# A change to a kernel

A Trainium2 kernel in Tile for eight cores. Each change is traced through the code before it is run; then its result is given, and at the end why.

## The inputs

From the reference program:

~~~python
kernel_name = 'mk_xattn_ffn_d1_seqx_r8_f3c8b1'
~~~

The reference program's inputs, by name, type and shape, before any split over the cores:

~~~text
x: bfloat16 [64, 64, 256]
ctx_2048: bfloat16 [64, 64, 256]
L0_xattn_Wq: bfloat16 [64, 64]
L0_xattn_bq: bfloat16 [64]
L0_xattn_Wk: bfloat16 [64, 64]
L0_xattn_bk: bfloat16 [64]
L0_xattn_Wv: bfloat16 [64, 64]
L0_xattn_bv: bfloat16 [64]
L0_xattn_Wo: bfloat16 [64, 64]
L0_xattn_bo: bfloat16 [64]
L0_ffn_Wr: bfloat16 [16, 256]
L0_ffn_bias: bfloat16 [16]
L0_ffn_Wg: bfloat16 [16, 256, 128]
L0_ffn_Wu: bfloat16 [16, 256, 128]
L0_ffn_Wd: bfloat16 [16, 128, 256]
L0_ffn_sWg: bfloat16 [256, 128]
L0_ffn_sWu: bfloat16 [256, 128]
L0_ffn_sWd: bfloat16 [128, 256]
~~~

## The kernel

This version passes the check below.

~~~python
import math
import ml_dtypes
import numpy as np
import concourse.bass as bass
import concourse.tile as tile
from concourse import mybir
_N_CORES = 8
BF = mybir.dt.bfloat16
F32 = mybir.dt.float32
U32 = mybir.dt.uint32
ACT = mybir.ActivationFunctionType
ALU = mybir.AluOpType
E = 16
def input_shard_spec():
    ax = ("core_a", "core_b", "hbm")
    return {"x": (ax, None, None), "ctx_2048": (ax, None, None)}
def _consts():
    bf = ml_dtypes.bfloat16
    pq = np.zeros((64, 256), np.float32)
    pk = np.zeros((64, 256), np.float32)
    for h in range(8):
        for r in range(32):
            col = h * 32 + r
            ch = r % 8
            for m, rot in ((pq, r >= 16), (pk, (r // 8) % 2 == 1)):
                if not rot:
                    m[h * 8 + ch, col] = 1.0
                elif ch < 4:
                    m[h * 8 + ch + 4, col] = -1.0
                else:
                    m[h * 8 + ch - 4, col] = 1.0
    cb = np.zeros((128, 640), np.float32)
    cb[:64, 0:256] = pq
    cb[:64, 256:512] = pk
    cb[:, 512:640] = np.eye(128)
    inv = (1.0 / 10000.0 ** (np.arange(0, 8, 2, dtype=np.float32) / 8)).astype(np.float32)
    t = np.arange(256, dtype=np.float32)
    ct = np.zeros((128, 512 + 16), np.float32)
    for p in range(128):
        r = p % 32
        f = (t * inv[r % 4]).astype(np.float32)
        ct[p, 0:256] = np.sin(f) if r >= 16 else np.cos(f)
        ct[p, 256:512] = np.sin(f) if (r // 8) % 2 else np.cos(f)
    ct[:, 512:528] = np.arange(16)
    return cb.astype(bf), ct
def kernel(tc: tile.TileContext, ins: dict, outs: list) -> None:
    nc = tc.nc
    out = outs[0]
    x, ctx = ins["x"], ins["ctx_2048"]
    g_ = lambda n: ins["L0_ffn_" + n]
    a_ = lambda n: ins["L0_xattn_" + n]
    cb_np, ct_np = _consts()
    cb_d = nc.inline_tensor(cb_np, name="k_cb")
    ct_d = nc.inline_tensor(ct_np, name="k_ct")
    PS = bass.MemoryType.PSUM
    with (
        tc.tile_pool(name="cst", bufs=1) as cst,
        tc.tile_pool(name="wk", bufs=2) as wk,
        tc.tile_pool(name="psS", bufs=2, space=PS) as psS,
        tc.tile_pool(name="psW", bufs=2, space=PS) as psW,
        tc.tile_pool(name="psV", bufs=1, space=PS) as psV,
        tc.tile_pool(name="psY", bufs=1, space=PS) as psY,
    ):
        xs = cst.tile([128, 4, 256], BF, name="xs")
        nc.sync.dma_start(out=xs[:], in_=x.rearrange("(q two) c t -> (two c) q t", two=2))
        cs = cst.tile([128, 4, 256], BF, name="cs")
        nc.scalar.dma_start(out=cs[:], in_=ctx.rearrange("(q two) c t -> (two c) q t", two=2))
        cb = cst.tile([128, 640], BF, name="cb")
        nc.gpsimd.dma_start(out=cb[:], in_=cb_d[:, :])
        w4 = cst.tile([64, 4, 2, 64], BF, name="w4")
        for i, (n, eng) in enumerate((("Wq", nc.sync), ("Wk", nc.scalar), ("Wv", nc.sync), ("Wo", nc.scalar))):
            eng.dma_start(out=w4[:, i, 0, :], in_=a_(n)[:, :])
        ct = cst.tile([128, 528], F32, name="ct")
        nc.gpsimd.dma_start(out=ct[:], in_=ct_d[:, :])
        bqk = cst.tile([64, 2], BF, name="bqk")
        bvo = cst.tile([128, 2], BF, name="bvo")
        with nc.allow_non_contiguous_dma(reason="small bias columns"):
            nc.sync.dma_start(out=bqk[:, 0:1], in_=a_("bq")[:].unsqueeze(1))
            nc.scalar.dma_start(out=bqk[:, 1:2], in_=a_("bk")[:].unsqueeze(1))
            for hf in range(2):
                nc.gpsimd.dma_start(out=bvo[64 * hf : 64 * hf + 64, 0:1], in_=a_("bv")[:].unsqueeze(1))
                nc.gpsimd.dma_start(out=bvo[64 * hf : 64 * hf + 64, 1:2], in_=a_("bo")[:].unsqueeze(1))
        wr = cst.tile([16, 256], BF, name="wr")
        nc.sync.dma_start(out=wr[:], in_=g_("Wr")[:, :])
        rb = cst.tile([128, 16], BF, name="rb")
        nc.sync.dma_start(out=rb[:], in_=g_("bias")[:].unsqueeze(0).to_broadcast((128, 16)))
        wg = cst.tile([128, 17, 2, 128], BF, name="wg")
        wu = cst.tile([128, 17, 2, 128], BF, name="wu")
        wd = cst.tile([128, 17, 256], BF, name="wd")
        for t_, n in ((wg, "Wg"), (wu, "Wu")):
            nc.sync.dma_start(out=t_[:, 16, :, :], in_=g_("s" + n).rearrange("(k p) i -> p k i", p=128))
        nc.sync.dma_start(out=wd[:, 16, :], in_=g_("sWd")[:, :])
        for e0 in (0, 8):
            for t_, n in ((wg, "Wg"), (wu, "Wu")):
                nc.sync.dma_start(
                    out=t_[:, e0 : e0 + 8, :, :],
                    in_=g_(n)[e0 : e0 + 8].rearrange("e (k p) i -> p e k i", p=128),
                )
            nc.sync.dma_start(out=wd[:, e0 : e0 + 8, :], in_=g_("Wd")[e0 : e0 + 8].rearrange("e i h -> i e h"))
        ident = cb[:, 512:640]
        nc.vector.tensor_copy(w4[:, :, 1, :], w4[:, :, 0, :])
        wqk = cst.tile([128, 2, 256], BF, name="wqk")
        for i in range(2):
            ps = psW.tile([128, 512], F32, name="wps", tag="w")
            nc.tensor.matmul(
                ps[:, :256], w4[:, i, :, :].rearrange("p a b -> p (a b)"), cb[:64, i * 256 : (i + 1) * 256], start=True, stop=True
            )
            nc.vector.tensor_copy(wqk[:, i, :], ps[:, :256])
        bexp = cst.tile([128, 4], F32, name="bexp")
        ps = psW.tile([128, 512], F32, name="wps", tag="w")
        for i in range(2):
            for gq in range(2):
                c0 = i * 2 + gq
                nc.tensor.matmul(
                    ps[:, c0 : c0 + 1],
                    cb[:64, i * 256 + gq * 128 : i * 256 + gq * 128 + 128],
                    bqk[:, i : i + 1],
                    start=True,
                    stop=True,
                )
        nc.vector.tensor_copy(bexp[:], ps[:, 0:4])
        wvo = cst.tile([128, 2, 128], BF, name="wvo")
        nc.vector.memset(wvo[:], 0.0)
        ps = psW.tile([128, 512], F32, name="wps", tag="w")
        for i in range(2):
            nc.tensor.matmul(
                ps[:, i * 64 : i * 64 + 64], w4[:, 2 + i, :, :].rearrange("p a b -> p (a b)"), ident[:64, :64], start=True, stop=True
            )
        for hf in range(2):
            sl = slice(64 * hf, 64 * hf + 64)
            nc.vector.tensor_copy(wvo[sl, :, sl], ps[sl, 0:128].rearrange("p (i c) -> p i c", i=2))
        ps = psW.tile([128, 512], F32, name="wps", tag="w")
        nc.tensor.matmul(ps[:, 0:1], wvo[:, 1, :], bvo[:, 0:1], start=True, stop=True)
        boe = cst.tile([128, 1], F32, name="boe")
        nc.vector.tensor_tensor(boe[:], ps[:, 0:1], bvo[:, 1:2], ALU.add)
        wrT = cst.tile([128, 2, 16], BF, name="wrT")
        psb = psW.tile([128, 1024], BF, name="wpsb", tag="w")
        for k in range(2):
            nc.tensor.transpose(psb[:, k * 16 : k * 16 + 16], wr[:, k * 128 : k * 128 + 128], ident[:16, :16])
        nc.vector.tensor_copy(wrT[:], psb[:, 0:32].rearrange("p (k e) -> p k e", k=2))
        powc = cst.tile([128, 4], F32, name="powc")
        nc.gpsimd.memset(powc[:], -0.5)
        xn = cst.tile([128, 4, 256], BF, name="xn")
        for q in range(4):
            st = wk.tile([128, 6], F32, name="st1", bufs=4)
            mv = wk.tile([128, 2], F32, name="mv1", bufs=4)
            rs = wk.tile([128, 2], F32, name="rs1", bufs=4)
            nc.vector.bn_stats(st[:], xs[:, q, :])
            nc.vector.bn_aggr(mv[:], st[:])
            nc.gpsimd.tensor_scalar_add(rs[:, 1:2], mv[:, 1:2], 1e-5)
            nc.gpsimd.tensor_tensor(rs[:, 0:1], rs[:, 1:2], powc[:, 0:1], ALU.pow)
            nc.vector.tensor_scalar(xn[:, q, :], xs[:, q, :], mv[:, 0:1], rs[:, 0:1], ALU.subtract, ALU.mult)
        va = cst.tile([128, 8, 2, 8, 9], BF, name="va")
        nc.gpsimd.memset(va[:, :, :, :, 8:9], 1.0)
        def v_proj(q):
            ps = psW.tile([128, 512], F32, name="wps", tag="w")
            for sh in range(2):
                nc.tensor.matmul(
                    ps[:, sh * 128 : sh * 128 + 128], cs[:, q, sh * 128 : sh * 128 + 128], wvo[:, 0, :], start=True, stop=True
                )
            for b in range(2):
                nc.vector.tensor_copy(
                    va[:, 2 * q + b, :, :, 0:8],
                    ps[:, 0:256].rearrange("p (sh b h c) -> p sh b h c", sh=2, b=2, h=8)[:, :, b],
                )
        def qk_proj(b):
            q, pb = b // 2, 64 * (b % 2)
            res = []
            for i, src in ((0, xn), (1, cs)):
                ps = psW.tile([128, 512], F32, name="wps", tag="w")
                d = wk.tile([128, 2, 256], BF, name="qe" if i == 0 else "ke", bufs=3)
                for gq in range(2):
                    nc.tensor.matmul(
                        ps[:, gq * 256 : gq * 256 + 256],
                        wqk[pb : pb + 64, i, gq * 128 : gq * 128 + 128],
                        src[pb : pb + 64, q, :],
                        start=True,
                        stop=True,
                    )
                for gq in range(2):
                    nc.vector.scalar_tensor_tensor(
                        d[:, gq, :],
                        ps[:, gq * 256 : gq * 256 + 256],
                        bexp[:, 2 * i + gq : 2 * i + gq + 1],
                        ct[:, i * 256 : i * 256 + 256],
                        ALU.add,
                        ALU.mult,
                    )
                res.append(d)
            return res
        def attention(b, qe, ke, att):
            pv = psV.tile([128, 2, 8, 9], F32, name="pv")
            for hp in range(4):
                gq, j0 = hp // 2, 2 * (hp % 2)
                s = psS.tile([128, 2, 2, 256], F32, name="s", tag="s")
                for sh in range(2):
                    for jj in range(2):
                        r = slice(32 * (j0 + jj), 32 * (j0 + jj) + 32)
                        nc.tensor.matmul(
                            s[:, jj, sh, :], ke[r, gq, sh * 128 : sh * 128 + 128], qe[r, gq, :], start=True, stop=True
                        )
                p = wk.tile([128, 2, 2, 256], BF, name="p", bufs=3)
                nc.scalar.activation(p[:], s[:], ACT.Exp, scale=1.0 / math.sqrt(8.0))
                for jj in range(2):
                    h = 2 * hp + jj
                    for th in range(2):
                        for sh in range(2):
                            nc.tensor.matmul(
                                pv[:, th, h, :],
                                p[:, jj, sh, th * 128 : th * 128 + 128],
                                va[:, b, sh, h, :],
                                start=(sh == 0),
                                stop=(sh == 1),
                            )
            rec = wk.tile([128, 2, 8, 1], F32, name="rec")
            nc.vector.reciprocal(rec[:], pv[:, :, :, 8:9])
            nc.vector.tensor_tensor(
                att[:, :, b % 2, :].rearrange("p th (h c) -> p th h c", h=8),
                pv[:, :, :, 0:8],
                rec[:].to_broadcast((128, 2, 8, 8)),
                ALU.mult,
            )
        def post_attn(q, att, x1, hT, wts):
            psb = psW.tile([128, 1024], BF, name="wpsb", tag="w")
            for th in range(2):
                nc.tensor.transpose(
                    psb[:, th * 128 : th * 128 + 128], att[:, th, :, :].rearrange("p b o -> p (b o)"), ident
                )
            attT = wk.tile([128, 256], BF, name="attT")
            nc.vector.tensor_copy(attT[:], psb[:, 0:256])
            ps = psW.tile([128, 512], F32, name="wps", tag="w")
            nc.tensor.matmul(ps[:, 0:256], wvo[:, 1, :], attT[:], start=True, stop=True)
            c = q % 2
            xr = x1[:, c, :]
            nc.vector.scalar_tensor_tensor(xr, ps[:, 0:256], boe[:, 0:1], xs[:, q, :], ALU.add, ALU.add)
            st = wk.tile([128, 6], F32, name="st2")
            mv = wk.tile([128, 2], F32, name="mv2")
            rs = wk.tile([128, 2], F32, name="rs2")
            nc.vector.bn_stats(st[:], xr)
            nc.vector.bn_aggr(mv[:], st[:])
            nc.gpsimd.tensor_scalar_add(rs[:, 1:2], mv[:, 1:2], 1e-5)
            nc.gpsimd.tensor_tensor(rs[:, 0:1], rs[:, 1:2], powc[:, 0:1], ALU.pow)
            hn = wk.tile([128, 256], F32, name="hn")
            hl = wk.tile([128, 2, 256], BF, name="hl")
            nc.vector.tensor_scalar(hn[:], xr, mv[:, 0:1], rs[:, 0:1], ALU.subtract, ALU.mult)
            nc.vector.tensor_copy(hl[:, 0, :], hn[:])
            nc.gpsimd.tensor_tensor(hl[:, 1, :], hn[:], hl[:, 0, :], ALU.subtract)
            psb = psW.tile([128, 1024], BF, name="wpsb", tag="w")
            for l in range(2):
                for k in range(2):
                    nc.tensor.transpose(
                        psb[:, (2 * l + k) * 128 : (2 * l + k) * 128 + 128], hl[:, l, k * 128 : k * 128 + 128], ident
                    )
            hlo = wk.tile([128, 2, 128], BF, name="hlo")
            ts = slice(c * 128, c * 128 + 128)
            nc.vector.tensor_copy(hT[:, :, ts], psb[:, 0:256].rearrange("p (k t) -> p k t", k=2))
            nc.vector.tensor_copy(hlo[:], psb[:, 256:512].rearrange("p (k t) -> p k t", k=2))
            ps = psW.tile([128, 512], F32, name="wps", tag="w")
            for k in range(2):
                nc.tensor.matmul(ps[:, 0:16], hT[:, k, ts], wrT[:, k, :], start=(k == 0), stop=False)
            for k in range(2):
                nc.tensor.matmul(ps[:, 0:16], hlo[:, k, :], wrT[:, k, :], start=False, stop=(k == 1))
            lg = wk.tile([128, 16], F32, name="lg")
            nc.vector.tensor_tensor(lg[:], ps[:, 0:16], rb[:], ALU.add)
            m8 = wk.tile([128, 8], F32, name="m8")
            i8 = wk.tile([128, 8], U32, name="i8")
            i8f = wk.tile([128, 2], F32, name="i8f")
            sm = wk.tile([128, 8], F32, name="sm")
            ex = wk.tile([128, 16], F32, name="ex")
            mk = wk.tile([128, 2, 16], F32, name="mk")
            wt = wk.tile([128, 16], BF, name="wt")
            nc.vector.max(m8[:], lg[:])
            nc.vector.max_index(i8[:], m8[:], lg[:])
            nc.vector.tensor_scalar(sm[:, 0:1], m8[:, 0:1], -1.0, None, ALU.mult)
            nc.vector.tensor_copy(i8f[:], i8[:, 0:2])
            nc.scalar.activation(ex[:], lg[:], ACT.Exp, bias=sm[:, 0:1], accum_out=sm[:, 1:2])
            nc.scalar.activation(sm[:, 2:3], m8[:, 1:2], ACT.Exp, bias=sm[:, 0:1])
            nc.vector.tensor_scalar(mk[:, 0, :], ct[:, 512:528], i8f[:, 0:1], None, ALU.is_equal)
            nc.vector.scalar_tensor_tensor(mk[:, 1, :], ct[:, 512:528], i8f[:, 1:2], mk[:, 0, :], ALU.is_equal, ALU.add)
            nc.vector.scalar_tensor_tensor(sm[:, 3:4], sm[:, 1:2], 1e-9, sm[:, 2:3], ALU.mult, ALU.add)
            nc.vector.tensor_scalar(sm[:, 4:5], sm[:, 3:4], 1.0, 2.0, ALU.add, ALU.mult)
            nc.vector.reciprocal(sm[:, 5:6], sm[:, 4:5])
            nc.vector.scalar_tensor_tensor(wt[:], ex[:], sm[:, 5:6], mk[:, 1, :], ALU.mult, ALU.mult)
            psb = psW.tile([128, 1024], BF, name="wpsb", tag="w")
            nc.tensor.transpose(psb[:16, 0:128], wt[:], ident)
            nc.vector.tensor_copy(wts[:, ts], psb[:16, 0:128])
        def ffn(hf, hT, wb, x1, pool, per):
            y = psY.tile([128, 2, 256], F32, name="y")
            order = [16] + list(range(16))
            groups = [order[0:1]] + [order[i : i + per] for i in range(1, 17, per)]
            for gi, es in enumerate(groups):
                n = len(es)
                if per == 1:
                    gt = psW.tile([128, 512], F32, name="wps", tag="w")
                    gu = gt[:].rearrange("p (a w t) -> p a w t", a=1, w=2)
                else:
                    gt = psS.tile([128, 2, 2, 256], F32, name="s", tag="s")
                    gu = gt[:, 0:n]
                for a, e in enumerate(es):
                    for w, wt_ in ((0, wg), (1, wu)):
                        for k in range(2):
                            nc.tensor.matmul(gu[:, a, w, :], wt_[:, e, k, :], hT[:, k, :], start=(k == 0), stop=(k == 1))
                th = wk.tile([128, per, 256], F32, name=f"th{per}", bufs=3)
                av = wk.tile([128, per, 256], F32, name=f"av{per}", bufs=3)
                bv_ = wk.tile([128, per, 256], BF, name=f"bv{per}", bufs=4)
                nc.scalar.activation(th[:, 0:n], gu[:, :, 0, :], ACT.Tanh, scale=0.5)
                nc.vector.scalar_tensor_tensor(av[:, 0:n], th[:, 0:n], 1.0, gu[:, :, 0, :], ALU.add, ALU.mult)
                if es[0] == 16:
                    nc.vector.scalar_tensor_tensor(bv_[:, 0:n], av[:, 0:n], 0.5, gu[:, :, 1, :], ALU.mult, ALU.mult)
                    cv = bv_
                else:
                    nc.vector.tensor_tensor(bv_[:, 0:n], av[:, 0:n], gu[:, :, 1, :], ALU.mult)
                    cv = wk.tile([128, per, 256], BF, name=f"cv{per}", bufs=4)
                    eng = nc.gpsimd if gi % 2 == 0 else nc.vector
                    eng.tensor_tensor(cv[:, 0:n], bv_[:, 0:n], wb[:, es[0] : es[0] + n, :], ALU.mult)
                for a, e in enumerate(es):
                    for c in range(2):
                        nc.tensor.matmul(
                            y[:, c, :],
                            cv[:, a, c * 128 : c * 128 + 128],
                            wd[:, e, :],
                            start=(gi == 0 and c == 0),
                            stop=(gi == len(groups) - 1 and a == n - 1),
                            skip_group_check=True,
                        )
            mine = wk.tile([128, 2, 256], BF, name="mine")
            nc.vector.tensor_tensor(mine[:], y[:], x1[:], ALU.add)
            return mine
        every = [cst.tile([128, 8, 512], BF, name=f"every{h}") for h in range(2)]
        def gather(hf, mine):
            with tc.collective(replica_groups=[list(range(8))], shared_outs=[every[hf][:]], sems=1) as cc:
                (recv,) = cc.sems
                inc = cc.remote_dma_broadcast_einops(
                    every[hf][:], mine[:].rearrange("p c t -> p (c t)"), remote_sem=recv, repeat="R p f -> S p R f"
                )
                cc.wait_inc(recv, inc, acquire=[every[hf][:]])
            ov = out.rearrange("(r s two) c t -> s (two c) r t", s=4, two=2)
            for c in range(2):
                eng = nc.sync
                eng.dma_start(out=ov[2 * hf + c], in_=every[hf][:, :, c * 256 : c * 256 + 256])
        for hf in range(2):
            x1 = cst.tile([128, 2, 256], F32, name=f"x1_{hf}")
            hT = cst.tile([128, 2, 256], BF, name=f"hT_{hf}")
            wts = cst.tile([16, 256], BF, name=f"wts_{hf}")
            wb = cst.tile([128, 16, 256], BF, name=f"wb_{hf}")
            for q in (2 * hf, 2 * hf + 1):
                att = wk.tile([128, 2, 2, 64], BF, name="att")
                v_proj(q)
                for b in (2 * q, 2 * q + 1):
                    qe, ke = qk_proj(b)
                    attention(b, qe, ke, att)
                post_attn(q, att, x1, hT, wts)
            scr = nc.dram_tensor(f"k_scr{hf}", [16, 256], BF)
            nc.sync.dma_start(out=scr[:, :], in_=wts[:])
            nc.sync.dma_start(out=wb[:], in_=scr[:, :].unsqueeze(0).to_broadcast((128, 16, 256)))
            mine = ffn(hf, hT, wb, x1, None, 1 if hf == 0 else 2)
            gather(hf, mine)
~~~

## The check

Each version is built for the chip and then run in the instruction-level simulator with its race detector on. The run must end, and the outputs must be finite and agree with the reference within bounds. A version can fail by a data race, a semaphore race, a deadlock, NaN or inf, wrong values, a read of memory that it has not written, or a refusal by the build. The simulator fills memory that was never written with NaN and refuses most reads of bytes that still belong to an earlier tile. Tile gives a tile its slot at its first write; tiles of one tag take their slots in the order in which the code first writes them, while other ready work may be reordered; a deadlock over slots is found when the kernel is built.

## Change 1, to the kernel above

~~~diff
--- before.py
+++ after.py
@@ -16,31 +16,25 @@
     return {"x": (ax, None, None), "ctx_2048": (ax, None, None)}
 def _consts():
     bf = ml_dtypes.bfloat16
-    pq = np.zeros((64, 256), np.float32)
-    pk = np.zeros((64, 256), np.float32)
+    cb = np.zeros((128, 384), np.float32)
     for h in range(8):
-        for r in range(32):
-            col = h * 32 + r
-            ch = r % 8
-            for m, rot in ((pq, r >= 16), (pk, (r // 8) % 2 == 1)):
-                if not rot:
-                    m[h * 8 + ch, col] = 1.0
-                elif ch < 4:
-                    m[h * 8 + ch + 4, col] = -1.0
+        g, j = h // 4, h % 4
+        for ch in range(8):
+            col = g * 32 + ch * 4 + j
+            for d in (0, 64):
+                cb[h * 8 + ch, col + d] = 1.0
+                if ch < 4:
+                    cb[h * 8 + ch + 4, 128 + col + d] = -1.0
                 else:
-                    m[h * 8 + ch - 4, col] = 1.0
-    cb = np.zeros((128, 640), np.float32)
-    cb[:64, 0:256] = pq
-    cb[:64, 256:512] = pk
-    cb[:, 512:640] = np.eye(128)
+                    cb[h * 8 + ch - 4, 128 + col + d] = 1.0
+    cb[:, 256:384] = np.eye(128)
     inv = (1.0 / 10000.0 ** (np.arange(0, 8, 2, dtype=np.float32) / 8)).astype(np.float32)
     t = np.arange(256, dtype=np.float32)
     ct = np.zeros((128, 512 + 16), np.float32)
     for p in range(128):
-        r = p % 32
-        f = (t * inv[r % 4]).astype(np.float32)
-        ct[p, 0:256] = np.sin(f) if r >= 16 else np.cos(f)
-        ct[p, 256:512] = np.sin(f) if (r // 8) % 2 else np.cos(f)
+        f = (t * inv[((p % 32) // 4) % 4]).astype(np.float32)
+        ct[p, 0:256] = np.cos(f)
+        ct[p, 256:512] = np.sin(f)
     ct[:, 512:528] = np.arange(16)
     return cb.astype(bf), ct
 def kernel(tc: tile.TileContext, ins: dict, outs: list) -> None:
@@ -61,99 +55,122 @@
         tc.tile_pool(name="psV", bufs=1, space=PS) as psV,
         tc.tile_pool(name="psY", bufs=1, space=PS) as psY,
     ):
+        wtile = lambda: psW.tile([128, 512], F32, name="wps", tag="w")
+        wtileb = lambda: psW.tile([128, 1024], BF, name="wpsb", tag="w")
         xs = cst.tile([128, 4, 256], BF, name="xs")
         nc.sync.dma_start(out=xs[:], in_=x.rearrange("(q two) c t -> (two c) q t", two=2))
+        cb = cst.tile([128, 384], BF, name="cb")
+        nc.scalar.dma_start(out=cb[:], in_=cb_d[:, :])
+        w4 = cst.tile([64, 4, 2, 64], BF, name="w4")
+        nc.sync.dma_start(out=w4[:, 1, 0, :], in_=a_("Wk")[:, :])
         cs = cst.tile([128, 4, 256], BF, name="cs")
         nc.scalar.dma_start(out=cs[:], in_=ctx.rearrange("(q two) c t -> (two c) q t", two=2))
-        cb = cst.tile([128, 640], BF, name="cb")
-        nc.gpsimd.dma_start(out=cb[:], in_=cb_d[:, :])
-        w4 = cst.tile([64, 4, 2, 64], BF, name="w4")
-        for i, (n, eng) in enumerate((("Wq", nc.sync), ("Wk", nc.scalar), ("Wv", nc.sync), ("Wo", nc.scalar))):
-            eng.dma_start(out=w4[:, i, 0, :], in_=a_(n)[:, :])
+        nc.sync.dma_start(out=w4[:, 0, 0, :], in_=a_("Wq")[:, :])
+        nc.sync.dma_start(out=w4[:, 2, 0, :], in_=a_("Wv")[:, :])
         ct = cst.tile([128, 528], F32, name="ct")
         nc.gpsimd.dma_start(out=ct[:], in_=ct_d[:, :])
         bqk = cst.tile([64, 2], BF, name="bqk")
         bvo = cst.tile([128, 2], BF, name="bvo")
+        dmy = cst.tile([128, 2], F32, name="dmy")
         with nc.allow_non_contiguous_dma(reason="small bias columns"):
-            nc.sync.dma_start(out=bqk[:, 0:1], in_=a_("bq")[:].unsqueeze(1))
-            nc.scalar.dma_start(out=bqk[:, 1:2], in_=a_("bk")[:].unsqueeze(1))
+            nc.gpsimd.dma_start(out=bqk[:, 0:1], in_=a_("bq")[:].unsqueeze(1))
+            nc.gpsimd.dma_start(out=bqk[:, 1:2], in_=a_("bk")[:].unsqueeze(1))
+            nc.sync.dma_start(out=w4[:, 3, 0, :], in_=a_("Wo")[:, :])
             for hf in range(2):
-                nc.gpsimd.dma_start(out=bvo[64 * hf : 64 * hf + 64, 0:1], in_=a_("bv")[:].unsqueeze(1))
-                nc.gpsimd.dma_start(out=bvo[64 * hf : 64 * hf + 64, 1:2], in_=a_("bo")[:].unsqueeze(1))
+                nc.sync.dma_start(out=bvo[64 * hf : 64 * hf + 64, 0:1], in_=a_("bv")[:].unsqueeze(1))
+                nc.sync.dma_start(out=bvo[64 * hf : 64 * hf + 64, 1:2], in_=a_("bo")[:].unsqueeze(1))
+        nc.vector.memset(dmy[:], 0.0)
+        nc.scalar.activation(dmy[:, 0:1], dmy[:, 1:2], ACT.Exp)
         wr = cst.tile([16, 256], BF, name="wr")
-        nc.sync.dma_start(out=wr[:], in_=g_("Wr")[:, :])
         rb = cst.tile([128, 16], BF, name="rb")
-        nc.sync.dma_start(out=rb[:], in_=g_("bias")[:].unsqueeze(0).to_broadcast((128, 16)))
         wg = cst.tile([128, 17, 2, 128], BF, name="wg")
         wu = cst.tile([128, 17, 2, 128], BF, name="wu")
         wd = cst.tile([128, 17, 256], BF, name="wd")
-        for t_, n in ((wg, "Wg"), (wu, "Wu")):
-            nc.sync.dma_start(out=t_[:, 16, :, :], in_=g_("s" + n).rearrange("(k p) i -> p k i", p=128))
-        nc.sync.dma_start(out=wd[:, 16, :], in_=g_("sWd")[:, :])
-        for e0 in (0, 8):
+        def late_loads():
+            nc.sync.dma_start(out=wr[:], in_=g_("Wr")[:, :])
+            nc.sync.dma_start(out=rb[:], in_=g_("bias")[:].unsqueeze(0).to_broadcast((128, 16)))
             for t_, n in ((wg, "Wg"), (wu, "Wu")):
-                nc.sync.dma_start(
-                    out=t_[:, e0 : e0 + 8, :, :],
-                    in_=g_(n)[e0 : e0 + 8].rearrange("e (k p) i -> p e k i", p=128),
-                )
-            nc.sync.dma_start(out=wd[:, e0 : e0 + 8, :], in_=g_("Wd")[e0 : e0 + 8].rearrange("e i h -> i e h"))
-        ident = cb[:, 512:640]
-        nc.vector.tensor_copy(w4[:, :, 1, :], w4[:, :, 0, :])
-        wqk = cst.tile([128, 2, 256], BF, name="wqk")
-        for i in range(2):
-            ps = psW.tile([128, 512], F32, name="wps", tag="w")
-            nc.tensor.matmul(
-                ps[:, :256], w4[:, i, :, :].rearrange("p a b -> p (a b)"), cb[:64, i * 256 : (i + 1) * 256], start=True, stop=True
-            )
-            nc.vector.tensor_copy(wqk[:, i, :], ps[:, :256])
-        bexp = cst.tile([128, 4], F32, name="bexp")
-        ps = psW.tile([128, 512], F32, name="wps", tag="w")
-        for i in range(2):
-            for gq in range(2):
-                c0 = i * 2 + gq
-                nc.tensor.matmul(
-                    ps[:, c0 : c0 + 1],
-                    cb[:64, i * 256 + gq * 128 : i * 256 + gq * 128 + 128],
-                    bqk[:, i : i + 1],
-                    start=True,
-                    stop=True,
-                )
-        nc.vector.tensor_copy(bexp[:], ps[:, 0:4])
+                nc.sync.dma_start(out=t_[:, 16, :, :], in_=g_("s" + n).rearrange("(k p) i -> p k i", p=128))
+            nc.sync.dma_start(out=wd[:, 16, :], in_=g_("sWd")[:, :])
+            for e0 in (0, 8):
+                for t_, n in ((wg, "Wg"), (wu, "Wu")):
+                    nc.sync.dma_start(
+                        out=t_[:, e0 : e0 + 8, :, :],
+                        in_=g_(n)[e0 : e0 + 8].rearrange("e (k p) i -> p e k i", p=128),
+                    )
+                nc.sync.dma_start(out=wd[:, e0 : e0 + 8, :], in_=g_("Wd")[e0 : e0 + 8].rearrange("e i h -> i e h"))
+        ident = cb[:, 256:384]
+        wbd = cst.tile([128, 2, 2, 128], BF, name="wbd")
+        nc.gpsimd.memset(wbd[:], 0.0)
+        km = [cst.tile([128, 4, 256], BF, name=f"km{q}") for q in range(4)]
+        for q in range(4):
+            nc.gpsimd.memset(km[q][:], 0.0)
+        va = cst.tile([128, 8, 2, 8, 9], BF, name="va")
+        nc.gpsimd.memset(va[:, :, :, :, 8:9], 1.0)
+        powc = cst.tile([128, 4], F32, name="powc")
+        nc.gpsimd.memset(powc[:], -0.5)
         wvo = cst.tile([128, 2, 128], BF, name="wvo")
         nc.vector.memset(wvo[:], 0.0)
-        ps = psW.tile([128, 512], F32, name="wps", tag="w")
-        for i in range(2):
+        bexp = cst.tile([128, 4], F32, name="bexp")
+        def prep_qk(i):
+            nc.vector.tensor_copy(w4[:, i, 1, :], w4[:, i, 0, :])
+            ps = wtile()
             nc.tensor.matmul(
-                ps[:, i * 64 : i * 64 + 64], w4[:, 2 + i, :, :].rearrange("p a b -> p (a b)"), ident[:64, :64], start=True, stop=True
+                ps[:, :128],
+                w4[:, i, :, :].rearrange("p a b -> p (a b)"),
+                cb[:64, 0:256].rearrange("p (r d o) -> p r d o", r=2, d=2)[:, :, 0, :],
+                start=True,
+                stop=True,
             )
-        for hf in range(2):
-            sl = slice(64 * hf, 64 * hf + 64)
-            nc.vector.tensor_copy(wvo[sl, :, sl], ps[sl, 0:128].rearrange("p (i c) -> p i c", i=2))
-        ps = psW.tile([128, 512], F32, name="wps", tag="w")
-        nc.tensor.matmul(ps[:, 0:1], wvo[:, 1, :], bvo[:, 0:1], start=True, stop=True)
+            for hf in range(2):
+                sl = slice(64 * hf, 64 * hf + 64)
+                nc.vector.tensor_copy(wbd[sl, i, :, sl], ps[sl, 0:128].rearrange("p (r o) -> p r o", r=2))
+        def prep_bias():
+            ps = wtile()
+            for i in range(2):
+                for r in range(2):
+                    c0 = i * 2 + r
+                    nc.tensor.matmul(
+                        ps[:, c0 : c0 + 1], cb[:64, r * 128 : r * 128 + 128], bqk[:, i : i + 1], start=True, stop=True
+                    )
+            nc.vector.tensor_copy(bexp[:], ps[:, 0:4])
+        def prep_vo(i):
+            nc.vector.tensor_copy(w4[:, 2 + i, 1, :], w4[:, 2 + i, 0, :])
+            ps = wtile()
+            nc.tensor.matmul(
+                ps[:, 0:64], w4[:, 2 + i, :, :].rearrange("p a b -> p (a b)"), ident[:64, :64], start=True, stop=True
+            )
+            for hf in range(2):
+                sl = slice(64 * hf, 64 * hf + 64)
+                nc.vector.tensor_copy(wvo[sl, i, sl], ps[sl, 0:64])
         boe = cst.tile([128, 1], F32, name="boe")
-        nc.vector.tensor_tensor(boe[:], ps[:, 0:1], bvo[:, 1:2], ALU.add)
         wrT = cst.tile([128, 2, 16], BF, name="wrT")
-        psb = psW.tile([128, 1024], BF, name="wpsb", tag="w")
-        for k in range(2):
-            nc.tensor.transpose(psb[:, k * 16 : k * 16 + 16], wr[:, k * 128 : k * 128 + 128], ident[:16, :16])
-        nc.vector.tensor_copy(wrT[:], psb[:, 0:32].rearrange("p (k e) -> p k e", k=2))
-        powc = cst.tile([128, 4], F32, name="powc")
-        nc.gpsimd.memset(powc[:], -0.5)
+        def prep_late():
+            prep_vo(1)
+            ps = wtile()
+            nc.tensor.matmul(ps[:, 0:1], wvo[:, 1, :], bvo[:, 0:1], start=True, stop=True)
+            nc.vector.tensor_tensor(boe[:], ps[:, 0:1], bvo[:, 1:2], ALU.add)
+            psb = wtileb()
+            for k in range(2):
+                nc.tensor.transpose(psb[:, k * 16 : k * 16 + 16], wr[:, k * 128 : k * 128 + 128], ident[:16, :16])
+            nc.vector.tensor_copy(wrT[:], psb[:, 0:32].rearrange("p (k e) -> p k e", k=2))
         xn = cst.tile([128, 4, 256], BF, name="xn")
-        for q in range(4):
-            st = wk.tile([128, 6], F32, name="st1", bufs=4)
-            mv = wk.tile([128, 2], F32, name="mv1", bufs=4)
-            rs = wk.tile([128, 2], F32, name="rs1", bufs=4)
-            nc.vector.bn_stats(st[:], xs[:, q, :])
-            nc.vector.bn_aggr(mv[:], st[:])
-            nc.gpsimd.tensor_scalar_add(rs[:, 1:2], mv[:, 1:2], 1e-5)
-            nc.gpsimd.tensor_tensor(rs[:, 0:1], rs[:, 1:2], powc[:, 0:1], ALU.pow)
-            nc.vector.tensor_scalar(xn[:, q, :], xs[:, q, :], mv[:, 0:1], rs[:, 0:1], ALU.subtract, ALU.mult)
-        va = cst.tile([128, 8, 2, 8, 9], BF, name="va")
-        nc.gpsimd.memset(va[:, :, :, :, 8:9], 1.0)
+        mv1 = cst.tile([128, 4, 2], F32, name="mv1")
+        rs1 = cst.tile([128, 2, 4], F32, name="rs1")
+        def ln1(qs):
+            q0, n = qs[0], len(qs)
+            for q in qs:
+                st = wk.tile([128, 6], F32, name="st1", bufs=4)
+                nc.vector.bn_stats(st[:], xs[:, q, :])
+                nc.vector.bn_aggr(mv1[:, q, :], st[:])
+            nc.vector.tensor_scalar(rs1[:, 0, q0 : q0 + n], mv1[:, q0 : q0 + n, 1], 1e-5, None, ALU.add)
+            nc.gpsimd.tensor_tensor(rs1[:, 1, q0 : q0 + n], rs1[:, 0, q0 : q0 + n], powc[:, 0:n], ALU.pow)
+            for q in qs:
+                nc.vector.tensor_scalar(
+                    xn[:, q, :], xs[:, q, :], mv1[:, q, 0:1], rs1[:, 1, q : q + 1], ALU.subtract, ALU.mult
+                )
         def v_proj(q):
-            ps = psW.tile([128, 512], F32, name="wps", tag="w")
+            ps = wtile()
             for sh in range(2):
                 nc.tensor.matmul(
                     ps[:, sh * 128 : sh * 128 + 128], cs[:, q, sh * 128 : sh * 128 + 128], wvo[:, 0, :], start=True, stop=True
@@ -163,55 +180,64 @@
                     va[:, 2 * q + b, :, :, 0:8],
                     ps[:, 0:256].rearrange("p (sh b h c) -> p sh b h c", sh=2, b=2, h=8)[:, :, b],
                 )
-        def qk_proj(b):
-            q, pb = b // 2, 64 * (b % 2)
-            res = []
-            for i, src in ((0, xn), (1, cs)):
-                ps = psW.tile([128, 512], F32, name="wps", tag="w")
-                d = wk.tile([128, 2, 256], BF, name="qe" if i == 0 else "ke", bufs=3)
-                for gq in range(2):
+        qd = [cst.tile([128, 256], BF, name=f"qd{q}") for q in range(4)]
+        def qk_proj(q, i):
+            src = (xn, cs)[i]
+            ps = wtile()
+            for r in range(2):
+                nc.tensor.matmul(
+                    ps[:, r * 256 : r * 256 + 256], wbd[:, i, r, :], src[:, q, :], start=True, stop=True
+                )
+            tmp = wk.tile([128, 2, 256], F32, name="rot", bufs=3)
+            for r in range(2):
+                nc.vector.scalar_tensor_tensor(
+                    tmp[:, r, :],
+                    ps[:, r * 256 : r * 256 + 256],
+                    bexp[:, 2 * i + r : 2 * i + r + 1],
+                    ct[:, r * 256 : r * 256 + 256],
+                    ALU.add,
+                    ALU.mult,
+                )
+            eng = nc.vector if q == 0 else nc.gpsimd
+            if i == 0:
+                eng.tensor_tensor(qd[q][:], tmp[:, 0, :], tmp[:, 1, :], ALU.add)
+            else:
+                kd = wk.tile([128, 256], BF, name="kd", bufs=2)
+                eng.tensor_tensor(kd[:], tmp[:, 0, :], tmp[:, 1, :], ALU.add)
+                for j in range(4):
+                    nc.sync.dma_start(out=km[q][j::4, j, :], in_=kd[j::4, :])
+        pvs = {}
+        def scores(u):
+            b, j = u // 4, u % 4
+            q = b // 2
+            s = psS.tile([128, 2, 2, 256], F32, name="s", tag="s")
+            for sh in range(2):
+                for g in range(2):
+                    r = slice(32 * (2 * (b % 2) + g), 32 * (2 * (b % 2) + g) + 32)
                     nc.tensor.matmul(
-                        ps[:, gq * 256 : gq * 256 + 256],
-                        wqk[pb : pb + 64, i, gq * 128 : gq * 128 + 128],
-                        src[pb : pb + 64, q, :],
-                        start=True,
-                        stop=True,
+                        s[:, g, sh, :], km[q][r, j, sh * 128 : sh * 128 + 128], qd[q][r, :], start=True, stop=True
                     )
-                for gq in range(2):
-                    nc.vector.scalar_tensor_tensor(
-                        d[:, gq, :],
-                        ps[:, gq * 256 : gq * 256 + 256],
-                        bexp[:, 2 * i + gq : 2 * i + gq + 1],
-                        ct[:, i * 256 : i * 256 + 256],
-                        ALU.add,
-                        ALU.mult,
-                    )
-                res.append(d)
-            return res
-        def attention(b, qe, ke, att):
-            pv = psV.tile([128, 2, 8, 9], F32, name="pv")
-            for hp in range(4):
-                gq, j0 = hp // 2, 2 * (hp % 2)
-                s = psS.tile([128, 2, 2, 256], F32, name="s", tag="s")
-                for sh in range(2):
-                    for jj in range(2):
-                        r = slice(32 * (j0 + jj), 32 * (j0 + jj) + 32)
+            p = wk.tile([128, 2, 2, 256], BF, name="p", bufs=3)
+            nc.scalar.activation(p[:], s[:], ACT.Exp, scale=1.0 / math.sqrt(8.0))
+            return p
+        def pvmm(u, p):
+            b, j = u // 4, u % 4
+            if j == 0:
+                pvs[b] = psV.tile([128, 2, 8, 9], F32, name="pv")
+            pv = pvs[b]
+            for g in range(2):
+                h = 4 * g + j
+                for th in range(2):
+                    for sh in range(2):
                         nc.tensor.matmul(
-                            s[:, jj, sh, :], ke[r, gq, sh * 128 : sh * 128 + 128], qe[r, gq, :], start=True, stop=True
+                            pv[:, th, h, :],
+                            p[:, g, sh, th * 128 : th * 128 + 128],
+                            va[:, b, sh, h, :],
+                            start=(sh == 0),
+                            stop=(sh == 1),
                         )
-                p = wk.tile([128, 2, 2, 256], BF, name="p", bufs=3)
-                nc.scalar.activation(p[:], s[:], ACT.Exp, scale=1.0 / math.sqrt(8.0))
-                for jj in range(2):
-                    h = 2 * hp + jj
-                    for th in range(2):
-                        for sh in range(2):
-                            nc.tensor.matmul(
-                                pv[:, th, h, :],
-                                p[:, jj, sh, th * 128 : th * 128 + 128],
-                                va[:, b, sh, h, :],
-                                start=(sh == 0),
-                                stop=(sh == 1),
-                            )
+        def norm(b, att):
+            pv = pvs.pop(b)
             rec = wk.tile([128, 2, 8, 1], F32, name="rec")
             nc.vector.reciprocal(rec[:], pv[:, :, :, 8:9])
             nc.vector.tensor_tensor(
@@ -221,45 +247,54 @@
                 ALU.mult,
             )
         def post_attn(q, att, x1, hT, wts):
-            psb = psW.tile([128, 1024], BF, name="wpsb", tag="w")
+            yield
+            psb = wtileb()
             for th in range(2):
                 nc.tensor.transpose(
                     psb[:, th * 128 : th * 128 + 128], att[:, th, :, :].rearrange("p b o -> p (b o)"), ident
                 )
+            yield
             attT = wk.tile([128, 256], BF, name="attT")
             nc.vector.tensor_copy(attT[:], psb[:, 0:256])
-            ps = psW.tile([128, 512], F32, name="wps", tag="w")
+            ps = wtile()
             nc.tensor.matmul(ps[:, 0:256], wvo[:, 1, :], attT[:], start=True, stop=True)
             c = q % 2
             xr = x1[:, c, :]
+            yield
             nc.vector.scalar_tensor_tensor(xr, ps[:, 0:256], boe[:, 0:1], xs[:, q, :], ALU.add, ALU.add)
             st = wk.tile([128, 6], F32, name="st2")
             mv = wk.tile([128, 2], F32, name="mv2")
             rs = wk.tile([128, 2], F32, name="rs2")
             nc.vector.bn_stats(st[:], xr)
             nc.vector.bn_aggr(mv[:], st[:])
-            nc.gpsimd.tensor_scalar_add(rs[:, 1:2], mv[:, 1:2], 1e-5)
+            yield
+            nc.vector.tensor_scalar(rs[:, 1:2], mv[:, 1:2], 1e-5, None, ALU.add)
             nc.gpsimd.tensor_tensor(rs[:, 0:1], rs[:, 1:2], powc[:, 0:1], ALU.pow)
+            yield
             hn = wk.tile([128, 256], F32, name="hn")
             hl = wk.tile([128, 2, 256], BF, name="hl")
             nc.vector.tensor_scalar(hn[:], xr, mv[:, 0:1], rs[:, 0:1], ALU.subtract, ALU.mult)
             nc.vector.tensor_copy(hl[:, 0, :], hn[:])
+            yield
             nc.gpsimd.tensor_tensor(hl[:, 1, :], hn[:], hl[:, 0, :], ALU.subtract)
-            psb = psW.tile([128, 1024], BF, name="wpsb", tag="w")
+            yield
+            psb = wtileb()
             for l in range(2):
                 for k in range(2):
                     nc.tensor.transpose(
                         psb[:, (2 * l + k) * 128 : (2 * l + k) * 128 + 128], hl[:, l, k * 128 : k * 128 + 128], ident
                     )
+            yield
             hlo = wk.tile([128, 2, 128], BF, name="hlo")
             ts = slice(c * 128, c * 128 + 128)
             nc.vector.tensor_copy(hT[:, :, ts], psb[:, 0:256].rearrange("p (k t) -> p k t", k=2))
             nc.vector.tensor_copy(hlo[:], psb[:, 256:512].rearrange("p (k t) -> p k t", k=2))
-            ps = psW.tile([128, 512], F32, name="wps", tag="w")
+            ps = wtile()
             for k in range(2):
                 nc.tensor.matmul(ps[:, 0:16], hT[:, k, ts], wrT[:, k, :], start=(k == 0), stop=False)
             for k in range(2):
                 nc.tensor.matmul(ps[:, 0:16], hlo[:, k, :], wrT[:, k, :], start=False, stop=(k == 1))
+            yield
             lg = wk.tile([128, 16], F32, name="lg")
             nc.vector.tensor_tensor(lg[:], ps[:, 0:16], rb[:], ALU.add)
             m8 = wk.tile([128, 8], F32, name="m8")
@@ -273,46 +308,65 @@
             nc.vector.max_index(i8[:], m8[:], lg[:])
             nc.vector.tensor_scalar(sm[:, 0:1], m8[:, 0:1], -1.0, None, ALU.mult)
             nc.vector.tensor_copy(i8f[:], i8[:, 0:2])
+            yield
             nc.scalar.activation(ex[:], lg[:], ACT.Exp, bias=sm[:, 0:1], accum_out=sm[:, 1:2])
             nc.scalar.activation(sm[:, 2:3], m8[:, 1:2], ACT.Exp, bias=sm[:, 0:1])
             nc.vector.tensor_scalar(mk[:, 0, :], ct[:, 512:528], i8f[:, 0:1], None, ALU.is_equal)
             nc.vector.scalar_tensor_tensor(mk[:, 1, :], ct[:, 512:528], i8f[:, 1:2], mk[:, 0, :], ALU.is_equal, ALU.add)
             nc.vector.scalar_tensor_tensor(sm[:, 3:4], sm[:, 1:2], 1e-9, sm[:, 2:3], ALU.mult, ALU.add)
-            nc.vector.tensor_scalar(sm[:, 4:5], sm[:, 3:4], 1.0, 2.0, ALU.add, ALU.mult)
+            nc.vector.tensor_scalar(sm[:, 4:5], sm[:, 3:4], 1.0, None, ALU.add)
+            yield
             nc.vector.reciprocal(sm[:, 5:6], sm[:, 4:5])
             nc.vector.scalar_tensor_tensor(wt[:], ex[:], sm[:, 5:6], mk[:, 1, :], ALU.mult, ALU.mult)
-            psb = psW.tile([128, 1024], BF, name="wpsb", tag="w")
+            yield
+            psb = wtileb()
             nc.tensor.transpose(psb[:16, 0:128], wt[:], ident)
             nc.vector.tensor_copy(wts[:, ts], psb[:16, 0:128])
-        def ffn(hf, hT, wb, x1, pool, per):
+        def ffn(hf, hT, wb, x1, early):
             y = psY.tile([128, 2, 256], F32, name="y")
             order = [16] + list(range(16))
-            groups = [order[0:1]] + [order[i : i + per] for i in range(1, 17, per)]
+            n_early = 9
+            groups = [[e] for e in order[:n_early]] if early else [order[0:1]]
+            i = sum(len(g) for g in groups)
+            groups += [order[k : k + 2] for k in range(i, 17, 2)]
             for gi, es in enumerate(groups):
                 n = len(es)
-                if per == 1:
-                    gt = psW.tile([128, 512], F32, name="wps", tag="w")
+                if early and gi < n_early:
+                    gt = wtile()
                     gu = gt[:].rearrange("p (a w t) -> p a w t", a=1, w=2)
+                    silu = False
                 else:
                     gt = psS.tile([128, 2, 2, 256], F32, name="s", tag="s")
                     gu = gt[:, 0:n]
+                    silu = True
                 for a, e in enumerate(es):
                     for w, wt_ in ((0, wg), (1, wu)):
                         for k in range(2):
                             nc.tensor.matmul(gu[:, a, w, :], wt_[:, e, k, :], hT[:, k, :], start=(k == 0), stop=(k == 1))
-                th = wk.tile([128, per, 256], F32, name=f"th{per}", bufs=3)
-                av = wk.tile([128, per, 256], F32, name=f"av{per}", bufs=3)
-                bv_ = wk.tile([128, per, 256], BF, name=f"bv{per}", bufs=4)
-                nc.scalar.activation(th[:, 0:n], gu[:, :, 0, :], ACT.Tanh, scale=0.5)
-                nc.vector.scalar_tensor_tensor(av[:, 0:n], th[:, 0:n], 1.0, gu[:, :, 0, :], ALU.add, ALU.mult)
+                av = wk.tile([128, 2, 256], F32, name="av", bufs=3)
+                bv_ = wk.tile([128, 2, 256], BF, name="bv", bufs=4)
+                if silu:
+                    nc.scalar.activation(av[:, 0:n], gu[:, :, 0, :], ACT.Silu)
+                else:
+                    th = wk.tile([128, 1, 256], F32, name="th", bufs=3)
+                    nc.scalar.activation(th[:, 0:n], gu[:, :, 0, :], ACT.Tanh, scale=0.5)
+                    yield
+                    nc.vector.scalar_tensor_tensor(av[:, 0:n], th[:, 0:n], 1.0, gu[:, :, 0, :], ALU.add, ALU.mult)
                 if es[0] == 16:
-                    nc.vector.scalar_tensor_tensor(bv_[:, 0:n], av[:, 0:n], 0.5, gu[:, :, 1, :], ALU.mult, ALU.mult)
+                    if silu:
+                        nc.vector.tensor_tensor(bv_[:, 0:n], av[:, 0:n], gu[:, :, 1, :], ALU.mult)
+                    else:
+                        nc.vector.scalar_tensor_tensor(bv_[:, 0:n], av[:, 0:n], 0.5, gu[:, :, 1, :], ALU.mult, ALU.mult)
                     cv = bv_
                 else:
-                    nc.vector.tensor_tensor(bv_[:, 0:n], av[:, 0:n], gu[:, :, 1, :], ALU.mult)
-                    cv = wk.tile([128, per, 256], BF, name=f"cv{per}", bufs=4)
-                    eng = nc.gpsimd if gi % 2 == 0 else nc.vector
+                    if silu:
+                        nc.vector.tensor_tensor(bv_[:, 0:n], av[:, 0:n], gu[:, :, 1, :], ALU.mult)
+                    else:
+                        nc.vector.scalar_tensor_tensor(bv_[:, 0:n], av[:, 0:n], 0.5, gu[:, :, 1, :], ALU.mult, ALU.mult)
+                    cv = wk.tile([128, 2, 256], BF, name="cv", bufs=4)
+                    eng = nc.gpsimd if not silu else nc.vector
                     eng.tensor_tensor(cv[:, 0:n], bv_[:, 0:n], wb[:, es[0] : es[0] + n, :], ALU.mult)
+                yield
                 for a, e in enumerate(es):
                     for c in range(2):
                         nc.tensor.matmul(
@@ -323,9 +377,10 @@
                             stop=(gi == len(groups) - 1 and a == n - 1),
                             skip_group_check=True,
                         )
+                yield
             mine = wk.tile([128, 2, 256], BF, name="mine")
             nc.vector.tensor_tensor(mine[:], y[:], x1[:], ALU.add)
-            return mine
+            gather(hf, mine)
         every = [cst.tile([128, 8, 512], BF, name=f"every{h}") for h in range(2)]
         def gather(hf, mine):
             with tc.collective(replica_groups=[list(range(8))], shared_outs=[every[hf][:]], sems=1) as cc:
@@ -338,20 +393,88 @@
             for c in range(2):
                 eng = nc.sync
                 eng.dma_start(out=ov[2 * hf + c], in_=every[hf][:, :, c * 256 : c * 256 + 256])
+        st_ = []
         for hf in range(2):
-            x1 = cst.tile([128, 2, 256], F32, name=f"x1_{hf}")
-            hT = cst.tile([128, 2, 256], BF, name=f"hT_{hf}")
-            wts = cst.tile([16, 256], BF, name=f"wts_{hf}")
-            wb = cst.tile([128, 16, 256], BF, name=f"wb_{hf}")
-            for q in (2 * hf, 2 * hf + 1):
-                att = wk.tile([128, 2, 2, 64], BF, name="att")
-                v_proj(q)
-                for b in (2 * q, 2 * q + 1):
-                    qe, ke = qk_proj(b)
-                    attention(b, qe, ke, att)
-                post_attn(q, att, x1, hT, wts)
-            scr = nc.dram_tensor(f"k_scr{hf}", [16, 256], BF)
-            nc.sync.dma_start(out=scr[:, :], in_=wts[:])
-            nc.sync.dma_start(out=wb[:], in_=scr[:, :].unsqueeze(0).to_broadcast((128, 16, 256)))
-            mine = ffn(hf, hT, wb, x1, None, 1 if hf == 0 else 2)
-            gather(hf, mine)
+            st_.append(
+                dict(
+                    x1=cst.tile([128, 2, 256], F32, name=f"x1_{hf}"),
+                    hT=cst.tile([128, 2, 256], BF, name=f"hT_{hf}"),
+                    wts=cst.tile([16, 256], BF, name=f"wts_{hf}"),
+                    wb=cst.tile([128, 16, 256], BF, name=f"wb_{hf}"),
+                )
+            )
+        def post(q, att):
+            d = st_[q // 2]
+            yield from post_attn(q, att, d["x1"], d["hT"], d["wts"])
+            if q % 2 == 1:
+                scr = nc.dram_tensor(f"k_scr{q // 2}", [16, 256], BF)
+                nc.sync.dma_start(out=scr[:, :], in_=d["wts"][:])
+                nc.sync.dma_start(out=d["wb"][:], in_=scr[:, :].unsqueeze(0).to_broadcast((128, 16, 256)))
+        def ffn_run(hf, early):
+            d = st_[hf]
+            yield from ffn(hf, d["hT"], d["wb"], d["x1"], early)
+        def pair_prep(q):
+            yield
+            v_proj(q)
+            yield
+            qk_proj(q, 1)
+            yield
+            yield
+            qk_proj(q, 0)
+        hi, lo = [], []
+        def step(qu):
+            while qu:
+                try:
+                    next(qu[0])
+                    return True
+                except StopIteration:
+                    qu.pop(0)
+            return False
+        def advance(nh, nl):
+            for _ in range(nh):
+                step(hi)
+            for _ in range(nl):
+                step(lo)
+        prep_qk(1)
+        prep_bias()
+        qk_proj(0, 1)
+        ln1([0])
+        prep_qk(0)
+        qk_proj(0, 0)
+        prep_vo(0)
+        v_proj(0)
+        ln1([1, 2, 3])
+        late_loads()
+        atts = {}
+        prev = None
+        for u in range(32):
+            b = u // 4
+            p = scores(u)
+            if u == 1:
+                prep_late()
+            if u % 8 == 2 and u < 24:
+                hi.insert(0, pair_prep(u // 8 + 1))
+            if prev is not None:
+                pu, pp = prev
+                pvmm(pu, pp)
+                if pu % 4 == 3:
+                    pb = pu // 4
+                    if pb % 2 == 0:
+                        atts[pb // 2] = wk.tile([128, 2, 2, 64], BF, name="att")
+                    norm(pb, atts[pb // 2])
+                    if pb % 2 == 1:
+                        hi.append(post(pb // 2, atts[pb // 2]))
+            prev = (u, p)
+            if u == 21:
+                lo.append(ffn_run(0, True))
+            advance(3, 3)
+        pvmm(*prev)
+        norm(7, atts[3])
+        hi.append(post(3, atts[3]))
+        while step(hi):
+            step(lo)
+        while step(lo):
+            pass
+        lo.append(ffn_run(1, False))
+        while step(lo):
+            pass
~~~

### Trace

1. Hunks in order.
   - `_consts`: `cb` shrinks to 384 columns (plain, rotated, identity), and `ct` becomes cos/sin by `((p % 32) // 4) % 4`.
   - Loads: DMA queues move, the weight loads go into `late_loads()`, and `dmy` is new.
   - Prologue: `wqk` becomes the block-diagonal `wbd`. `km0..3`, `qd0..3`, `mv1` and `rs1` are new, and the preparation steps become functions on tag "w".
   - Attention: `qk_proj(q, i)` adds tags `rot` and `kd` and four DMAs into `km[q]`. `scores`, `pvmm` and `norm` replace `attention`.
   - `post_attn` and `ffn` become generators. The weight loses its factor 2, and the FFN uses Tanh for nine single experts and Silu for pairs.
   - Driver: 32 units, with queues `hi` and `lo`.

2. Constants. Column `col = g * 32 + ch * 4 + j` is written at `col` and `col+64`, and the rotated set sits 128 higher. Head h = 4g+j, so head 5 (g=1, j=1), channel 2 lands at column 41, taking row 42. The rotated entry takes row 46 with −1. Partition 41 gives (41%32)//4 = 2, so the frequency index is 2. For channel 6, partition 57 gives 6%4 = 2, the same frequency. The signs are those of the old `pq`. The layout agrees.

3. Weights. `prep_qk` multiplies `[W|W]` (64×128) by `cb[:64, 0:256]` viewed as (r, d, o) at d=0, which is 2×64 = 128 columns into `ps[:, :128]`. The right operand has two free dimensions and the output one, with equal counts. The Trainium skill does not say how a builder compares those shapes; the array simply streams 128 columns. `wbd[sl, i, :, sl]` receives [64,2,64] from the same partitions. The off-diagonal blocks come from `nc.gpsimd.memset(wbd[:], 0.0)`, earlier in the code. `bexp` column 2i+r uses `cb[:64, r*128 : r*128+128]`, duplicated for both halves, and the reader indexes `2 * i + r`. It closes.

4. Is the masked K correct? `tmp[:,0]` is (k+b)·cos and `tmp[:,1]` is (rot(k)+rot(b))·sin; their sum is the rotary K. `km[q][j::4, j, :] = kd[j::4, :]` moves 32 partitions for each j, and the other rows of plane j stay zero from the memset. For b=1, g=1 the rows are 96..127, and plane j keeps the eight channels of head 4+j. The unmasked `qd` rows therefore meet zeros. The old product of cos/sin pairs expands to the same sum. Values agree.

5. Is the stepped partition legal? The one-row step rule that the Trainium skill gives on its SBUF page binds compute engines. These are DMAs, whose partition comes from dim 0, and the step of four partitions is in dim 0. The last dimension is 256 contiguous bf16. No compute operand uses `j::4`. Tile orders the DMA after the memset and before `scores`, since all name `km[q]`. `kd` has two slots, and each is released by its four DMAs.

6. PSUM space: `psS` takes 2×2 banks, `psW` 2, `psV` 1 and `psY` 1, which makes 8. Row tiles: in `scores`, g selects both the row group and the bank (`s[:, g, sh, :]`, 512 fp32 per g). The two row tiles write different banks. Reuse of a slot waits for the Exp that reads it, so the row-tile collision described by the skill's PSUM page does not occur.

7. Accumulation. In `pvmm`, sh is innermost, so each start/stop pair ends before the next start clears bits in the `pv` bank. `y` uses start only at gi=0, c=0, and its bank is shared with nothing. `psV` has one slot. At u=4, `pvmm(3)` then `norm(0)` are traced; `pvmm(4)`, which makes the next `pv`, comes at u=5. It is ordered.

8. Are the inputs of each pair written first? `pair_prep(1)` enters at u=2. Three steps run there, and it ends in the second step of u=3. `scores(8)` is its first reader. `pair_prep(2)` ends at u=11 before u=16, and `pair_prep(3)` at u=19 before u=24. `xn` 1..3 comes from `ln1([1, 2, 3])` before the loop. `wr`, `rb` and the weights are loaded in `late_loads()`, and `prep_late` follows at u=1.

9. Is `ffn(0)` traced before `post(1)` has written `hT`, `wts` and `wb`? `post_attn` has 12 yields, so it takes 13 calls. `post(1)` is appended at u=16.
   - u=16 makes calls 1–3 and u=17 makes 4–6.
   - u=18 goes to `pair_prep(3)`.
   - At u=19, one call goes to `pair_prep`; the next ends it and, inside `step`'s loop, makes `post` call 7; then call 8.
   - u=20 makes 9–11.
   - At u=21, call 12, then call 13 ends `post` with the `scr` and `wb` DMAs.

   `advance` runs `hi` before `lo`, so `ffn(0)` first steps after that. There is no slack here, but the order holds. `post(0)` ended at u=13.

10. Can the two "w" slots deadlock? A suspended `post` holds at most one tile: `attT` is copied before the next `wtile()`, and both copies of the second `psb` precede the router's `ps`. A suspended `ffn` holds at most one `gt`. A `pair_prep` inserted at the front over a suspended `post` would make three with `ffn`, but the last one ends at u=19 and `ffn` starts at u=21. `prep_late` at u=1 meets neither. At most two are live, and each release is traced before the next allocation that needs it.

11. Tag "s": `scores` allocates and reads in one call. The pair groups read `gu` entirely before their yield. `ffn(0)` makes 27 calls for nine singles over u=21..29, and pairs begin at u=30. No `s` tile is held across a yield. Tag `p` has three slots and two live. `att` has two: att(2) is first written at u=20, after both transposes of att(0).

12. FFN values. The old factor 1/2 sat in `sm[:, 4:5]` through ×2; it is gone. The Tanh path now multiplies by 0.5 for routed experts too, and Silu needs none. The single experts are 16, 0..7 and the pairs 8..15; in the second half 16, then eight pairs. `wb[:, es[0] : es[0] + n, :]` is contiguous. Silu is among the functions the skill's ScalarE page lists; its table set differs, which costs loads only.

13. Engines: the GpSimd adds and products read `tmp`, `bv_` and `wb`, all SBUF. `mv1[:, q0:q0+n, 1]` has a later step of two elements and partition step one. `dmy` is memset before its Exp. SBUF use does not grow in total.

14. Tail. After u=31, `ffn(0)` has made 33 of 36 calls, so its `gather` is traced during `post(3)`. It broadcasts before it waits, alike on every core, and the collective context closes inside that call. `ffn(1)` is traced after both queues are empty, so `y`'s single slot has been read by `mine`.

15. Weighing: no fault was found. The riskiest new access is `ffn(0)` reading `hT` and `wb` while `post(1)` may still be suspended. It is closed by `for _ in range(nh): step(hi)` standing before the `lo` loop at u=21. What remains open is builder acceptance of the stepped-partition DMA, the mixed-rank matmul and Silu. The forecast is a pass.

Verdict before the run: it passes the check (chance of passing: 77 in 100).

### Result

The version passed the check.

## Why change 1 passed

A near version read memory that it had not written, or went out of bounds:

~~~text
concourse.bass_interp.WorkerFailure: Worker process crashed during simulation: 1 (exit code 1), 2 (exit code 1), 3 (exit code 1), 4 (exit code 1), 5 (exit code 1), 6 (exit code 1), 7 (exit code 1), 8 (exit code 1)
Worker 1 raised RuntimeError: Attempt to read data for sbuf tensor qd3_166 (id: 36) accessed memory that's uninitialized
(The other workers' errors are in this exception's `raised`, and on stderr.)
~~~

From that version to this one:

~~~diff
--- before.py
+++ after.py
@@ -422,16 +422,18 @@
             yield
             qk_proj(q, 0)
-        bg = []
-        def advance(n):
-            for _ in range(n):
-                while bg:
-                    try:
-                        next(bg[0])
-                        break
-                    except StopIteration:
-                        bg.pop(0)
-        def drain_():
-            while bg:
-                advance(1)
+        hi, lo = [], []
+        def step(qu):
+            while qu:
+                try:
+                    next(qu[0])
+                    return True
+                except StopIteration:
+                    qu.pop(0)
+            return False
+        def advance(nh, nl):
+            for _ in range(nh):
+                step(hi)
+            for _ in range(nl):
+                step(lo)
         prep_qk(1)
         prep_bias()
@@ -452,5 +454,5 @@
                 prep_late()
             if u % 8 == 2 and u < 24:
-                bg.append(pair_prep(u // 8 + 1))
+                hi.insert(0, pair_prep(u // 8 + 1))
             if prev is not None:
                 pu, pp = prev
@@ -462,26 +464,17 @@
                     norm(pb, atts[pb // 2])
                     if pb % 2 == 1:
-                        bg.append(post(pb // 2, atts[pb // 2]))
-                        if pb == 3:
-                            bg.append(ffn_run(0, True))
+                        hi.append(post(pb // 2, atts[pb // 2]))
             prev = (u, p)
-            advance(3)
+            if u == 21:
+                lo.append(ffn_run(0, True))
+            advance(3, 3)
         pvmm(*prev)
         norm(7, atts[3])
-        bg.append(post(3, atts[3]))
-        g0, g1 = (bg[0], bg[1]) if len(bg) == 2 else (None, bg[0])
-        if g0 is not None:
-            done = False
-            while not done:
-                done = True
-                for g in (g1, g0):
-                    try:
-                        next(g)
-                        done = False
-                    except StopIteration:
-                        pass
-        else:
-            drain_()
-        bg.clear()
-        bg.append(ffn_run(1, False))
-        drain_()
+        hi.append(post(3, atts[3]))
+        while step(hi):
+            step(lo)
+        while step(lo):
+            pass
+        lo.append(ffn_run(1, False))
+        while step(lo):
+            pass
~~~

The easiest place to break is the pairwise preparation. `scores(24)` reads `qd[3]` and `km[3]`, and `pair_prep(3)` must be traced first. Here `hi.insert(0, pair_prep(u // 8 + 1))` at u=18 puts it ahead of the suspended `post(1)`. Three calls run at u=18, and the second step of u=19 ends it, five units before the reader. `lo.append(ffn_run(0, True))` keeps the long FFN on a queue of its own.

In the near version one list `bg` held everything. At u=16 `post(1)` and then `ffn_run(0, True)` were appended, and at u=18 `bg.append(pair_prep(u // 8 + 1))` went behind both. Units 16 to 23 give 8 × 3 = 24 steps: 12 yields of `post(1)`, then 12 of the FFN's 35. So `scores(24)` was traced before any write of `qd3`, which matches the message "qd3_166 ... uninitialized". Pair 2 escaped, since only `post(0)` stood ahead of it.

The deciding rule is Tile's: a reader is ordered only after a write already traced. The message agrees with it. By the same count either edit alone would bring pair 3 in before u=24; that is not run.

The trace in hindsight. Step 8 decided it: "`pair_prep(3)` at u=19 before u=24" is the count that the near version failed. Recounted, it holds: four yields and an end, so five calls from u=18. Step 9's 13 calls of `post(1)`, ending at u=21, also hold, as do step 14's 33 of 36 calls for `ffn(0)`. Step 9's "There is no slack here" is too strict: `post(1)` writes `hT` in call 9 at u=20, its 13 calls leave one `hi` step of u=21 unused, and `ffn(0)` first reads `wb` in its fifth call, at u=22.

Step 15 names `ffn(0)` reading `hT` and `wb` as the riskiest access; the near run shows that pair 3 was the place that had broken. The three doubts left in step 15, the stepped-partition DMA, the mixed-rank matmul and Silu, are settled for the build and the simulator. The chip is not run.

To carry over. When background generators share a queue with work that has a deadline, count the steps available before the first reader and the yields standing ahead of its producer, for each pair and not only the first.
